# A change to a kernel

A Trainium2 kernel in raw Bass. Each change is traced through the code before it is run; then its result is given, and at the end why.

## The inputs

From the reference program:

~~~python
kernel_name = 'mk_early_fusion_d1_tok_img768_r4_19c204'
~~~

The reference program's inputs, by name, type and shape:

~~~text
x: float32 [16, 3, 96, 96]
txt: float32 [16, 77, 192]
L0_tok_proj_w: float32 [192, 768]
L0_tok_proj_b: float32 [192]
L0_attn_w_qkv: float32 [192, 576]
L0_attn_b_qkv: float32 [576]
L0_attn_scale: float32 [12]
L0_attn_w_proj: float32 [192, 192]
L0_attn_b_proj: float32 [192]
L0_ffn_posembed: float32 [16, 192]
L0_ffn_pos_w: float32 [192, 192]
L0_ffn_pos_b: float32 [192]
L0_ffn_gate_w: float32 [192, 192]
L0_ffn_gate_b: float32 [192]
L0_ffn_eg_w: float32 [16, 96, 192]
L0_ffn_eu_w: float32 [16, 96, 192]
L0_ffn_ed_w: float32 [16, 192, 192]
L0_ffn_sg_w: float32 [192, 384]
L0_ffn_su_w: float32 [192, 384]
L0_ffn_sd_w: float32 [384, 192]
L0_ffn_ln_g: float32 [192]
L0_ffn_ln_b: float32 [192]
L0_ffn_m1_w: float32 [192, 192]
L0_ffn_m1_b: float32 [192]
L0_ffn_m2_w: float32 [192, 192]
L0_ffn_m2_b: float32 [192]
~~~

## The kernel

This version passes the check below. Parts that the changes do not touch are left out, as marked.

~~~python
from contextlib import ExitStack
import concourse.bass as bass
from concourse import mybir
F32 = mybir.dt.float32
BF16 = mybir.dt.bfloat16
U16 = mybir.dt.uint16
U8 = mybir.dt.uint8
ALU = mybir.AluOpType
ACT = mybir.ActivationFunctionType
AX_X = mybir.AxisListType.X
IMAGES, CHANNELS, SIDE, PATCH = 16, 3, 96, 16
PATCHES = (SIDE // PATCH) ** 2
TEXT = 77
TOK = PATCHES + TEXT
TOKENS = IMAGES * TOK
PDIM = CHANNELS * PATCH * PATCH
PCH = PDIM // 128
D = 192
HALF = D // 2
HEADS, DH = 12, 16
HG = HEADS // 4
EXPERTS = 16
TOP = D // 2
ROUNDS = TOP // 8
SHARED = 2 * D
GRP = 4
BPT = EXPERTS // GRP
COLS = GRP * TOP
TILE = 128
OCT = 16
PER = TILE // OCT
LO, HI = 16, D // 16
TILES = TOKENS // TILE
REST = TOKENS - TILES * TILE
PACK = TILE // REST
BANDS = EXPERTS // PACK
assert REST == OCT and PACK == PER
KINDS = 2 * PER + 1
LOW_P = 32
REST_UNITS = SHARED // D + BANDS
UNITS = EXPERTS + SHARED // D
# ... lines 42 to 44 left out
def build(nc, patches, txt, w_patch, b_patch, w_qk, scale, w_v, w_o, pos_t, w_pos, w_gate, b_gate, w_shared,
          w_sdown, w_exp, w_down, w_m1, w_m2, cols, ident_in, place_in, code_in, mask_in, out):
    tok_d = nc.dram_tensor("tok_d", [TOKENS, D], F32, kind="Internal").ap()
    norm_d = nc.dram_tensor("norm_d", [TOKENS, D], F32, kind="Internal").ap()
    normt_d = nc.dram_tensor("normt_d", [HALF, 2, TOKENS], F32, kind="Internal").ap()
    digit_d = nc.dram_tensor("digit_d", [2, 2, 2, TILE, COLS], BF16, kind="Internal").ap()
    with ExitStack() as ctx:
        def sb(name, shape, dt=F32):
            return ctx.enter_context(nc.sbuf_tensor(name, shape, dt))
        def sem(name):
            return ctx.enter_context(nc.semaphore(name))
        ident = sb("ident", [128, 128])
        wgate = sb("wgate", [HALF + 1, 2, EXPERTS, D])
        wshared = sb("wshared", [HALF, 2, 4, D])
        wsdown = sb("wsdown", [HALF, 4, D])
        wexp = sb("wexp", [TOP, EXPERTS, 2 * D])
        wdown = sb("wdown", [HALF, EXPERTS, 2, D])
# ... lines 62 to 67 left out
        powers = sb("powers", [128, 8])
        codef = sb("codef", [128, 2, 128])
        ps = ctx.enter_context(nc.psum_tensor("ps", [128, 8, 512], F32))
# ... lines 71 to 78 left out
def attention(nc, patches, txt, w_patch, b_patch, w_qk, scale, w_v, w_o, pos_t, w_pos, w_gate, b_gate, mask_in,
              tok_d, norm_d, normt_d, ident, wgate, gatew, pe_col, powers, ps, late, late_in, early_consts):
    with ExitStack() as ctx:
        def sb(name, shape, dt=F32):
            return ctx.enter_context(nc.sbuf_tensor(name, shape, dt))
# ... lines 84 to 132 left out
        x_turned, xt_ready = sem("x_turned"), sem("xt_ready")
# ... lines 134 to 180 left out
        def _(sp):
# ... lines 182 to 206 left out
            def slot(k, par, a, b, c):
                if a is not None and among(a + 2):
                    load_patches(a + 2, par)
                if a is not None and among(a + 1):
                    load_text(a + 1, 1 - par)
                if c is not None:
                    sp.wait_ge(h2_ready, c + 1)
                    steady(sp)
                    sp.dma_start(tok_d[bass.ds(c * TOK, TOK), :], h2[:]).then_inc(tok_out, 16)
                    sp.wait_ge(hs_ready, c + 1)
                    steady(sp)
                    sp.dma_start(norm_d[bass.ds(c * TOK, TOK), :], hs[:]).then_inc(norm_out, 16)
                    sp.wait_ge(hst_ready, c + 1)
                    steady(sp)
                    sp.dma_start(normt_d[:, :, bass.ds(c * TOK, TOK)], hst[:]).then_inc(normt_out, 16)
# ... lines 222 to 227 left out
        def _(pool):
# ... lines 229 to 236 left out
            def slot(k, par, a, b, c):
                if a is not None:
                    spread(a, 0, var1, ve1, rstd1, mv)
                if c is not None:
                    spread(c, 1, var2, ve2, rstd2, mv2)
                if a is not None:
                    pool.wait_ge(normed, a + 1)
                    steady(pool)
                    nc.gpsimd.tensor_copy(hkept[:, par, :], h[:, par, :]).then_inc(kept, 1)
            slots(pool, slot)
        @block.scalar
        def _(act):
# ... lines 249 to 263 left out
            def slot(k, par, a, b, c):
# ... lines 265 to 297 left out
        def _(dve):
# ... lines 299 to 321 left out
            def slot(k, par, a, b, c):
# ... lines 323 to 373 left out
        def _(pe):
# ... lines 375 to 415 left out
            def slot(k, par, a, b, c):
# ... lines 417 to 472 left out
            embed(0, 0)
            slots(pe, slot)
FINAL_ACT = {1: 0, 3: 1, 5: 2, 8: 3, 12: 4}
# ... lines 476 to 481 stand in the diff
    return first + [(2 + GRP * m + j, GRP * m + j, None) for j in range(GRP)]
def unit_spots(m):
    n = len(units_of(m))
    return [3 + 3 * j for j in range(n)] if n == 4 else [2 + 2 * j for j in range(n)]
def gate_spots():
    return {3: (0, 0), 6: (0, 1), 11: (1, 0), 14: (1, 1)}
# ... lines 488 to 493 stand in the diff
    dcode = sb("dcode", [TILE, 2, 2, 2, COLS], BF16)
    rows = sb("rows", [128, 2, OCT, COLS], BF16)
    codew = sb("codew", [128, 2, 128], BF16)
    code = sb("code", [TILE, 4, 2, COLS], BF16)
    ntop = sb("ntop", [TILE, 2, GRP])
    esum = sb("esum", [TILE, 2, GRP])
    einv = sb("einv", [TILE, 2, GRP])
# ... lines 501 to 504 left out
    xw = sb("xw", [TILE, GRP, TOP])
    xwt = sb("xwt", [TOP, GRP, TILE])
# ... lines 507 to 510 left out
    hid = sb("hid", [HALF, 2, 2, TILE])
    nt_gate = sb("nt_gate", [HALF + 1, 2, TILE])
    nt_mlp = sb("nt_mlp", [HALF, 2, TILE])
    nt_rest = sb("nt_rest", [HALF, 2, REST])
    nt_packed = sb("nt_packed", [HALF + 1, 2, BANDS, PACK, REST])
    hr = sb("hr", [HALF, OCT, LO])
    rest = sb("rest", [HALF, OCT, LO])
    parts = sb("parts", [HALF, OCT, 3, LO], BF16)
    table = sb("table", [128, OCT, 3, TILE], BF16)
    resid = sb("resid", [TILE, D])
# ... lines 521 to 527 left out
    fin = sb("fin", [TILE, D])
    nt_gate_in, nt_mlp_in, hr_in, resid_in = sem("nt_gate_in"), sem("nt_mlp_in"), sem("hr_in"), sem("resid_in")
    b_ones, b_codew = sem("b_ones"), sem("b_codew")
    gated, keys_ready = sem("gated"), sem("keys_ready")
    chain = sem("chain")
    plain = sem("plain")
    ranked, coded, digits_out, rows_in = sem("ranked"), sem("coded"), sem("digits_out"), sem("rows_in")
    inverted = sem("inverted")
# ... lines 536 to 539 left out
    looked, looked_out, picked_ready, placed = sem("looked"), sem("looked_out"), sem("picked_ready"), sem("placed")
    scaled, weighted, x_turned, xwt_ready = sem("scaled"), sem("weighted"), sem("x_turned"), sem("xwt_ready")
    gate_up, activated, half_hidden = sem("gate_up"), sem("activated"), sem("half_hidden")
    hidden, downed, biased = sem("hidden"), sem("downed"), sem("biased")
    y_out, mean_ready, squared, var_ready, rstd_ready = (sem("y_out"), sem("mean_ready"), sem("squared"),
# ... lines 545 to 547 left out
    m1_done, st1_ready, m2_done, m2_out, fin_ready = (sem("m1_done"), sem("st1_ready"), sem("m2_done"),
                                                      sem("m2_out"), sem("fin_ready"))
    out_done = sem("out_done")
    nt_rest_in, packed = sem("nt_rest_in"), sem("packed")
    passed = sem("passed")
    TABLE = 16 * PER
    def steady(eng):
# ... lines 555 to 624 stand in the diff
                sp.wait_ge(digits_out, 16 * n + 16)
                steady(sp)
                if not isinstance(n, int) or n >= 2:
                    sp.wait_ge(code_done, OCT * n - OCT)
                    steady(sp)
# ... lines 630 to 649 stand in the diff
            nc.vector.memset(nt_gate[HALF:HALF + 1, :, :], 1.0).then_inc(b_ones, 1)
            nc.vector.memset(st1[HALF:HALF + 1, :, :], 2.0).then_inc(b_ones, 1)
            nc.vector.memset(nt_packed[HALF:HALF + 1], 1.0).then_inc(b_ones, 1)
# ... lines 653 to 663 stand in the diff
                    two = [2 * pair, 2 * pair + 1]
                    for r in range(ROUNDS):
                        at = slice(8 * r, 8 * r + 8)
# ... lines 667 to 679 stand in the diff
                    found.then_inc(chain, 1)
                    done += 1
                    dve.wait_ge(chain, done)
                    if pair < many // 2 - 1:
# ... lines 684 to 690 stand in the diff
                        nc.vector.tensor_scalar(digits[:, par, 1, 0:many * TOP], src, LO - 1, None, ALU.bitwise_and).then_inc(ranked, 1)
                    dve.sem_clear(chain)
            slots(dve, slot)
# ... lines 694 to 707 stand in the diff
                if not isinstance(n, int) or n >= 2:
                    act.wait_ge(digits_out, 16 * n - 16)
                w = experts_of(n) * TOP
                nc.scalar.activation(dcode[:, par, :, 1, 0:w], digits[:, par, :, 0:w], ACT.Copy).then_inc(plain, 1)
            def exponentials(n, par, e):
                if e == 0 and (not isinstance(n, int) or n >= 2):
                    act.wait_ge(weighted, n - 1)
# ... lines 715 to 718 left out
            def code_out(n, o, first):
                act.wait_ge(code_done, OCT * n + o + 1)
                if not first or o >= 4:
                    act.wait_ge(picked_ready, OCT * n + o - 3)
# ... lines 723 to 733 stand in the diff
                    if mlp or o >= 4:
                        act.wait_ge(picked_ready, OCT * n + o - 3)
                    w = experts_of(n) * TOP
                    nc.scalar.activation(looked_s[:, o % 4, 0:w], ps[:, LOOK_B + o % 2, 0:w], ACT.Copy).then_inc(looked_out, 1)
                    if o + 2 < OCT:
# ... lines 739 to 765 stand in the diff
                    nc.scalar.activation(gu_s[:, u % 2], gu, ACT.Copy).then_inc(activated, 1)
                else:
                    nc.scalar.activation(tanh_s[:, u % 2, :, 0:width], gu[:, 0, :, 0:width], ACT.Tanh, scale=0.5)
                    for a in range(2):
                        ins = nc.scalar.activation(gu_s[:, u % 2, a, :, 0:width], gu[:, a, :, 0:width], ACT.Copy)
                    ins.then_inc(activated, 1)
            def scale_out(n, par):
                act.wait_ge(placed, OCT * n + OCT)
                act.wait_ge(inverted, n + 1)
                if not isinstance(n, int) or n >= 1:
                    act.wait_ge(weighted, n)
                for e in range(experts_of(n)):
                    ins = nc.scalar.activation(xs[:, e, :], ps[:, XG_B, e * TOP:(e + 1) * TOP], ACT.Copy,
# ... lines 779 to 785 stand in the diff
            def final(t, step):
                if step == 0:
                    act.wait_ge(mean_ready, t + 1)
                    nc.scalar.activation(ysq[:], y[:], ACT.Square, bias=st[:, 1:2], accum_out=st[:, 2:3]).then_inc(squared, 1)
                if step == 1:
                    act.wait_ge(shift_ready, t + 1)
                    nc.scalar.activation(yn[:], y[:], ACT.Identity, scale=st[:, 4:5], bias=st[:, 5:6]).then_inc(yn_ready, 1)
                if step == 2:
                    act.wait_ge(y_turned, t + 1)
                    for k in range(2):
                        ins = nc.scalar.activation(zt[:, k, :], ps[0:HALF, MISC_B, k * TILE:(k + 1) * TILE], ACT.Identity,
                                                   scale=colv[:, 2 + k:3 + k], bias=colv[:, 4 + k:5 + k])
                    ins.then_inc(zt_ready, 1)
                if step == 3:
                    act.wait_ge(m1_done, t + 1)
                    for k in range(2):
                        ins = nc.scalar.activation(st1[0:HALF, k, :], ps[0:HALF, MISC_B, (2 + k) * TILE:(3 + k) * TILE],
                                                   ACT.Identity, bias=colv[:, k:k + 1])
                    ins.then_inc(biased, 1)
                    act.wait_ge(biased, t + 1)
                    steady(act)
                    nc.scalar.activation(zt[:], st1[0:HALF], ACT.Tanh, scale=0.5).then_inc(tanh_ready, 1)
                if step == 4:
                    act.wait_ge(m2_done, t + 1)
                    if not (isinstance(t, int) and t == 0):
# ... lines 811 to 835 stand in the diff
        @block.gpsimd
        def _(pool):
            def split_part(t, step):
                if step == 0:
                    pool.wait_ge(hr_in, 16 * PER * t + 16 * PER)
# ... lines 841 to 844 left out
                    nc.gpsimd.tensor_copy(parts[:, :, 0, :], hr[:]).then_inc(rounded, 1)
                if step == 1:
                    pool.wait_ge(rounded, 3 * t + 1)
                    nc.gpsimd.tensor_tensor(rest[:], hr[:], parts[:, :, 0, :], ALU.subtract).then_inc(rounded, 1)
                if step == 2:
                    pool.wait_ge(rounded, 3 * t + 2)
                    steady(pool)
                    nc.gpsimd.tensor_copy(parts[:, :, 1, :], rest[:]).then_inc(rounded, 1)
# ... lines 853 to 867 stand in the diff
                for k in range(2):
                    t_ap, p_ap = nt_rest[:, k, :], pe_col[:, k, :]
                    nc.gpsimd.tensor_tensor(
                        nt_packed[0:HALF, k].rearrange("p b e j -> p (b e) j"),
                        bass.AP(tensor=t_ap.tensor, offset=t_ap.offset, ap=[list(t_ap.ap[0]), [0, EXPERTS], [1, REST]]),
                        bass.AP(tensor=p_ap.tensor, offset=p_ap.offset, ap=[list(p_ap.ap[0]), [1, EXPERTS], [0, REST]]),
                        ALU.mult).then_inc(packed, 1)
            def square(n, par):
                pool.wait_ge(plain, n + 1)
                w = slice(0, experts_of(n) * TOP)
# ... lines 878 to 890 stand in the diff
                        pool.wait_ge(placed, OCT * n + o - 3)
# ... lines 892 to 905 stand in the diff
                    pool.wait_ge(x_turned, n)
                e = slice(0, experts_of(n))
                nc.gpsimd.tensor_tensor(xw[:, e], xs[:, e], ew[:, par, e], ALU.mult).then_inc(weighted, 1)
            def final(t, step):
                if step == 0:
                    pool.wait_ge(y_out, t + 1)
                    steady(pool)
                    nc.gpsimd.tensor_scalar(st[:, 1:2], st[:, 0:1], -1.0 / D, 0.0, ALU.mult, ALU.add).then_inc(mean_ready, 1)
                if step == 1:
# ... lines 915 to 918 left out
                    nc.gpsimd.tensor_tensor(st[:, 4:5], st[:, 3:4], powers[:, 0:1], ALU.pow).then_inc(rstd_ready, 1)
# ... lines 920 to 926 left out
                if step == 3:
                    pool.wait_ge(m2_out, t + 1)
                    pool.wait_ge(resid_in, 16 * t + 16)
                    if not (isinstance(t, int) and t == 0):
                        pool.wait_ge(out_done, 16 * t)
                    r = slice(0, REST if is_rest(t) else TILE)
# ... lines 933 to 960 stand in the diff
                                           start=(k == 0), stop=(k == 1))
# ... lines 962 to 968 stand in the diff
                                               gatew[0:HALF + k, k, :], start=(k == 0), stop=(k == 1))
                ins.then_inc(gated, 1)
            def make_code(n, par, o, first):
                if not (first and o == 0):
                    pe.wait_ge(code_ready, OCT * n + o)
# ... lines 974 to 978 left out
            def first_codes(n, par, o):
                if o == 0:
                    pe.wait_ge(rows_in, 32 * n + 32)
                make_code(n, par, o, isinstance(n, int) and n == 0)
            def look(n, o, first):
                w = slice(0, experts_of(n) * TOP)
                pe.wait_ge(code_ready, OCT * n + o + 1)
                if not (first and o < 2):
                    pe.wait_ge(looked_out, OCT * n + o - 1)
# ... lines 988 to 990 left out
                ins.then_inc(looked, 1)
            def put(n, o, first):
                if o == 0 and not first:
                    pe.wait_ge(scaled, n)
                pe.wait_ge(picked_ready, OCT * n + o + 1)
# ... lines 996 to 1070 stand in the diff
                    pe.wait_ge(yn_ready, t + 1)
                    for k in range(2):
                        ins = nc.tensor.transpose(ps[0:HALF, MISC_B, k * TILE:(k + 1) * TILE], yn[:, k * HALF:(k + 1) * HALF], ident[:])
                    ins.then_inc(y_turned, 1)
                if step == 1:
                    pe.wait_ge(zt_ready, t + 1)
                    for c in range(2):
                        for k in range(2):
                            ins = nc.tensor.matmul(ps[0:HALF, MISC_B, (2 + c) * TILE:(3 + c) * TILE],
                                                   wm1[:, k, c * HALF:(c + 1) * HALF], zt[:, k, :], start=(k == 0), stop=(k == 1))
                    ins.then_inc(m1_done, 1)
                if step == 2:
                    pe.wait_ge(st1_ready, t + 1)
                    for k in range(2):
                        ins = nc.tensor.matmul(ps[:, MISC_B, 0:D], st1[0:HALF + k, k, :], wm2[0:HALF + k, k, :],
# ... lines 1086 to 1099 stand in the diff
                    look(n, o, not mlp)
                    if o == 1 and mlp:
                        turn_x(n - 1, t, g)
                    if o + 2 < OCT:
                        make_code(n, par, o + 2, False)
                    if o >= 3:
                        put(n, o - 3, not mlp)
                    if o in gates:
# ... lines 1108 to 1126 stand in the diff
                put(n, OCT - 2, False)
                if more:
                    first_codes(n + 1, 1 - par, 1)
                put(n, OCT - 1, False)
                for (u, e, half), spot in zip(units, spots):
                    if spot + 2 >= OCT:
# ... lines 1133 to 1157 stand in the diff
    import numpy as np
    import concourse.bacc as _bacc
    from concourse import mybir as _mybir
# ... lines 1161 to 1186 left out
    for a, n in enumerate((HI, LO)):
        for c in range(PER * n):
            at = LOW_P * a + c // n
# ... lines 1190 to 1216 left out
~~~

## The check

Each version is built for the chip and then run in the instruction-level simulator with its race detector on. The run must end, and the outputs must be finite and agree with the reference within bounds. A version can fail by a data race, a semaphore race, a deadlock, NaN or inf, wrong values, a read of memory that it has not written, or a refusal by the build. The simulator fills memory that was never written with NaN and refuses most reads of bytes that still belong to an earlier tile.

## Change 1, to the kernel above

~~~diff
--- before.py
+++ after.py
@@ -476,6 +476,8 @@
 FINAL_PE = {4: 0, 7: 1, 11: 2}
 FINAL_POOL = {0: 0, 2: 1, 9: 2, 13: 3}
 PREPARE = 9
+REST_LIST = [(0, None, 0), (1, None, 1), (2, "band", 0), (3, "band", 1)]
+assert len(REST_LIST) == REST_UNITS
 MISC_B, LOOK_B, XG_B, GU_B, Y_B, CODE_B = 0, 1, 3, 4, 5, 6
 def units_of(m):
     first = [(0, None, 0), (1, None, 1)] if m == 0 else []
@@ -488,6 +490,7 @@
 def experts(nc, sb, sem, tok_d, norm_d, normt_d, digit_d, out, ident, wgate, gatew, pe_col, wshared, wsdown, wexp, wdown,
             wm1, wm2, colv, place, powers, codef, ps):
     keys = sb("keys", [TILE, BPT, GRP, D])
+    keys_rest = sb("keys_rest", [TILE, BANDS, D])
     vals = sb("vals", [TILE, 2, GRP, TOP])
     idx = sb("idx", [TILE, 2, GRP, TOP], U16)
     digits = sb("digits", [TILE, 2, 2, COLS], U16)
@@ -555,70 +558,84 @@
         eng.sem_inc(passed, 1)
     def slots(eng, slot):
         slot(0, 0, False)
-        slot(0, 1, True)
-        slot(0, 2, True)
-        with eng.Fori(0, TILES - 2) as t:
+        for g in range(3):
+            slot(1, g, True)
+        with eng.Fori(1, TILES - 1) as t:
             slot(t, 3, True)
             for g in range(3):
                 slot(t + 1, g, True)
-        slot(TILES - 2, 3, True)
+        slot(TILES - 1, 3, True)
         for g in range(BPT):
-            slot(TILES - 1, g, True)
-        slot(TILES, 0, True)
+            slot(TILES, g, True)
+    def is_rest(t):
+        return isinstance(t, int) and t == 0
     def last_tile(t):
-        return isinstance(t, int) and t == TILES - 1
-    def is_rest(t):
         return isinstance(t, int) and t == TILES
+    def last_block(n):
+        return isinstance(n, int) and n == BPT * TILES
+    def parity(t, g):
+        return 0 if is_rest(t) else (g + 1) % 2
+    def block_no(t, g):
+        return 0 if is_rest(t) else BPT * (t - 1) + g + 1
+    def units_before(t):
+        return 0 if is_rest(t) else REST_UNITS + UNITS * (t - 1)
+    def pairs_before(t, g):
+        return 0 if is_rest(t) else BANDS // 2 + 2 * (BPT * (t - 1) + g)
     def experts_of(n):
-        return BANDS if isinstance(n, int) and n == TILES * BPT else GRP
+        return BANDS if isinstance(n, int) and n == 0 else GRP
+    def start(t):
+        return TILES * TILE if is_rest(t) else (t - 1) * TILE
+    def mlps(t, g):
+        m = (g - 1) % BPT
+        tm = t if g else t - 1
+        if is_rest(tm):
+            return tm, REST_LIST, unit_spots(3)
+        return tm, units_of(m), unit_spots(m)
     def gates_of(t, g):
-        if g % 2 == 0 or last_tile(t):
-            return {3: (0, 0)} if last_tile(t) and g == 1 else {}
+        if is_rest(t) or g % 2 == 0 or last_tile(t):
+            return {}
         return {o: (g - 1 + b, pair) for o, (b, pair) in gate_spots().items()}
     def gated_before(t, g):
-        if is_rest(t):
-            return 2 * BPT * TILES + 1
-        return 2 * BPT * t + 2 * BPT + ((1 if last_tile(t) else 4) if g in (2, 3) else 0)
+        return pairs_before(t + 1, 0) + (4 if g in (2, 3) and not last_tile(t) else 0)
     with nc.Block() as block:
         @block.sync
         def _(sp):
+            def load_tokens(t):
+                for j in range(PER):
+                    first = start(t) + (0 if is_rest(t) else j * OCT)
+                    sp.dma_start(hr[HI * j:HI * (j + 1), :, :],
+                                 norm_d[bass.ds(first, OCT), :].rearrange("o (hi lo) -> hi o lo", lo=LO)).then_inc(hr_in, 16)
             def load_gate(t):
-                sp.dma_start(nt_gate[0:HALF, :, :], normt_d[:, :, bass.ds(t * TILE, TILE)]).then_inc(nt_gate_in, 16)
-                for j in range(PER):
-                    src = norm_d[bass.ds(t * TILE + j * OCT, OCT), :].rearrange("o (hi lo) -> hi o lo", lo=LO)
-                    sp.dma_start(hr[HI * j:HI * (j + 1), :, :], src).then_inc(hr_in, 16)
-            def load_rest():
-                for j in range(PER):
-                    src = norm_d[TILES * TILE:TOKENS, :].rearrange("o (hi lo) -> hi o lo", lo=LO)
-                    sp.dma_start(hr[HI * j:HI * (j + 1), :, :], src).then_inc(hr_in, 16)
+                sp.dma_start(nt_gate[0:HALF, :, :], normt_d[:, :, bass.ds(start(t), TILE)]).then_inc(nt_gate_in, 16)
             def load_mlp(t):
-                sp.dma_start(nt_mlp[:], normt_d[:, :, bass.ds(t * TILE, TILE)]).then_inc(nt_mlp_in, 16)
+                sp.dma_start(nt_mlp[:], normt_d[:, :, bass.ds(start(t), TILE)]).then_inc(nt_mlp_in, 16)
             def build_table(t, part):
                 sp.wait_ge(split, t + 1)
-                if not (isinstance(t, int) and t == 0):
-                    sp.wait_ge(looked, OCT * BPT * t - OCT // 2 * (1 - part))
+                if not is_rest(t):
+                    sp.wait_ge(looked, OCT * block_no(t, 0) - OCT // 2 * (1 - part))
                 steady(sp)
                 octs = slice(OCT // 2 * part, OCT // 2 * (part + 1))
                 for j in range(PER):
                     sp.dma_start(table[HI * j:HI * (j + 1), octs, :, LO * j:LO * (j + 1)].rearrange("p o s l -> p (o s) l"),
                                  parts[HI * j:HI * (j + 1), octs].rearrange("p o s l -> p (o s) l")).then_inc(table_in[part], 16)
-            load_gate(0)
-            load_mlp(0)
             sp.dma_start(nt_rest[:], normt_d[:, :, TILES * TILE:TOKENS]).then_inc(nt_rest_in, 16)
+            load_tokens(0)
+            load_gate(1)
+            load_mlp(1)
+            sp.dma_start(resid[0:REST, :], tok_d[TILES * TILE:TOKENS, :]).then_inc(resid_in, 16)
             sp.wait_ge(b_ones, 5)
             build_table(0, 0)
             build_table(0, 1)
+            load_tokens(1)
             def slot(t, g, mlp):
-                n, par = t * BPT + g, g % 2
-                if g == 1:
-                    sp.wait_ge(gated, 2 * BPT * t + 2 * BPT)
+                n, par = block_no(t, g), parity(t, g)
+                if g == 1 and not last_tile(t):
+                    sp.wait_ge(gated, pairs_before(t + 1, 0))
                     steady(sp)
                     sp.wait_ge(split, t + 1)
                     steady(sp)
-                    if last_tile(t):
-                        load_rest()
-                    else:
-                        load_gate(t + 1)
+                    load_gate(t + 1)
+                    load_tokens(t + 1)
                 sp.wait_ge(coded, n + 1)
                 steady(sp)
                 sp.dma_start(digit_d[par].rearrange("a k p c -> p a k c"), dcode[:, par]).then_inc(digits_out, 16)
@@ -630,20 +647,21 @@
                 for a in range(2):
                     sp.dma_start(rows[LOW_P * a:LOW_P * a + 2 * PER, par, :, :],
                                  digit_d[par, a].rearrange("k (t o) c -> (k t) o c", o=OCT)).then_inc(rows_in, 16)
-                if g == 0 and mlp:
+                if is_rest(t):
+                    build_table(1, 0)
+                elif g == 0:
                     build_table(t, 1)
                 if g == 2 and not last_tile(t):
-                    sp.wait_ge(gate_up, UNITS * t + 2)
+                    sp.wait_ge(gate_up, units_before(t) + 2)
                     steady(sp)
                     load_mlp(t + 1)
                 if g == 3:
                     sp.wait_ge(fin_ready, t)
                     steady(sp)
-                    sp.dma_start(resid[:], tok_d[bass.ds(t * TILE, TILE), :]).then_inc(resid_in, 16)
-                    build_table(t + 1, 0)
+                    sp.dma_start(resid[:], tok_d[bass.ds(start(t), TILE), :]).then_inc(resid_in, 16)
+                    if not last_tile(t):
+                        build_table(t + 1, 0)
             slots(sp, slot)
-            sp.wait_ge(fin_ready, TILES)
-            sp.dma_start(resid[0:REST, :], tok_d[TILES * TILE:TOKENS, :]).then_inc(resid_in, 16)
             sp.wait_ge(out_done, 16 * TILES + 16)
         @block.vector
         def _(dve):
@@ -653,11 +671,12 @@
             nc.vector.memset(rows[:], 1.0).then_inc(b_ones, 1)
             nc.vector.memset(table[:], 0.0).then_inc(b_ones, 1)
             def slot(t, g, mlp):
-                n, par = t * BPT + g, g % 2
+                n, par = block_no(t, g), parity(t, g)
                 many = experts_of(n)
+                from_keys = keys_rest if is_rest(t) else keys[:, g]
                 for pair in range(many // 2):
-                    dve.wait_ge(keys_ready, 2 * n + pair + 1)
-                    if pair == 0 and mlp:
+                    dve.wait_ge(keys_ready, pairs_before(t, g) + pair + 1)
+                    if pair == 0 and not (isinstance(n, int) and n < 2):
                         dve.wait_ge(weights_ready, n - 1)
                     steady(dve)
                     done = 0
@@ -667,13 +686,13 @@
                         for x, e in enumerate(two):
                             if r:
                                 dve.wait_ge(chain, done - 1 + x)
-                            nc.vector.max(vals[:, par, e, at], keys[:, g, e, :]).then_inc(chain, 1)
+                            nc.vector.max(vals[:, par, e, at], from_keys[:, e, :]).then_inc(chain, 1)
                         done += 2
                         for x, e in enumerate(two):
                             dve.wait_ge(chain, done - 1 + x)
-                            found = nc.vector.max_index(idx[:, par, e, at], vals[:, par, e, at], keys[:, g, e, :])
+                            found = nc.vector.max_index(idx[:, par, e, at], vals[:, par, e, at], from_keys[:, e, :])
                             if r < ROUNDS - 1:
-                                nc.vector.match_replace(keys[:, g, e, :], vals[:, par, e, at], keys[:, g, e, :],
+                                nc.vector.match_replace(from_keys[:, e, :], vals[:, par, e, at], from_keys[:, e, :],
                                                         NEG).then_inc(chain, 1)
                         if r < ROUNDS - 1:
                             done += 2
@@ -684,7 +703,7 @@
                         nc.vector.drain()
                     else:
                         nc.vector.tensor_scalar(ntop[:, par, 0:many], vals[:, par, 0:many, 0], -1.0, None, ALU.mult)
-                        if mlp:
+                        if not (isinstance(n, int) and n < 2):
                             dve.wait_ge(plain, n - 1)
                         src = idx[:, par, 0:many].rearrange("p e r -> p (e r)")
                         nc.vector.tensor_scalar(digits[:, par, 0, 0:many * TOP], src, 4, None, ALU.logical_shift_right)
@@ -694,14 +713,14 @@
         @block.scalar
         def _(act):
             def keys_out(t, g, pair):
-                act.wait_ge(gated, 2 * (t * BPT + g) + pair + 1)
-                nc.scalar.activation(keys[:, g, 2 * pair:2 * pair + 2, :],
+                act.wait_ge(gated, pairs_before(t, g) + pair + 1)
+                nc.scalar.activation(keys_rest[:] if is_rest(t) else keys[:, g, 2 * pair:2 * pair + 2, :],
                                      ps[:, MISC_B, 0:2 * D].rearrange("p (e f) -> p e f", e=2),
                                      ACT.Copy).then_inc(keys_ready, 1)
-            def turned_out(n, bank=MISC_B):
+            def turned_out(n):
                 many = experts_of(n)
                 act.wait_ge(x_turned, n + 1)
-                nc.scalar.activation(xwt[:, 0:many], ps[0:TOP, bank, 0:many * TILE].rearrange("p (e j) -> p e j", e=many),
+                nc.scalar.activation(xwt[:, 0:many], ps[0:TOP, MISC_B, 0:many * TILE].rearrange("p (e j) -> p e j", e=many),
                                      ACT.Copy).then_inc(xwt_ready, 1)
             def prepare(n, par):
                 act.wait_ge(ranked, n + 1)
@@ -723,11 +742,8 @@
                 w = experts_of(n) * TOP
                 nc.scalar.activation(code[:, o % 4, :, 0:w], ps[:, CODE_B:CODE_B + 2, 0:w], ACT.Relu).then_inc(code_ready, 1)
             def slot(t, g, mlp):
-                n, par = t * BPT + g, g % 2
-                m = (g - 1) % BPT
-                tm = t if g else t - 1
-                units = units_of(m) if mlp else []
-                spots = unit_spots(m)
+                n, par = block_no(t, g), parity(t, g)
+                tm, units, spots = mlps(t, g) if mlp else (None, [], [])
                 gates = gates_of(t, g)
                 for o in range(OCT):
                     act.wait_ge(looked, OCT * n + o + 1)
@@ -739,27 +755,28 @@
                         code_out(n, o + 2, not mlp)
                     if o == 1 and mlp:
                         turned_out(n - 1)
-                    if o == PREPARE and not is_rest(t):
+                    if o == PREPARE and not last_block(n):
                         prepare(n + 1, 1 - par)
-                    if o > PREPARE and o - PREPARE <= experts_of(n + 1) and not is_rest(t):
+                    if o > PREPARE and o - PREPARE <= GRP and not last_block(n):
                         exponentials(n + 1, 1 - par, o - PREPARE - 1)
                     if o in gates:
                         keys_out(t + 1, *gates[o])
                     for (u, e, half), spot in zip(units, spots):
                         if spot == o:
                             activate(tm, u, e)
-                    if g == 2 and o in FINAL_ACT and not (isinstance(t, int) and t == 0):
+                    if g == 2 and o in FINAL_ACT:
                         final(t - 1, FINAL_ACT[o])
-                if not is_rest(t):
+                if not last_block(n):
                     code_out(n + 1, 0, False)
                     code_out(n + 1, 1, False)
                 scale_out(n, par)
-                if mlp and m == BPT - 1:
+                if mlp and g == 0:
                     y_taken(tm)
-            def activate(tm, u, e, width=TILE):
-                act.wait_ge(gate_up, UNITS * tm + u + 1)
-                if u >= 2 or not isinstance(tm, int):
-                    act.wait_ge(hidden, UNITS * tm + u - 1 if u else UNITS * tm)
+            def activate(tm, u, e):
+                width = REST if is_rest(tm) and e is None else TILE
+                act.wait_ge(gate_up, units_before(tm) + u + 1)
+                if u >= 2 or not is_rest(tm):
+                    act.wait_ge(hidden, units_before(tm) + u - 1)
                 gu = ps[0:HALF, GU_B, :].rearrange("p (a c j) -> p a c j", a=2, c=2)
                 if width == TILE:
                     nc.scalar.activation(tanh_s[:, u % 2], gu[:, 0], ACT.Tanh, scale=0.5)
@@ -779,7 +796,7 @@
                                                scale=einv[:, par, e:e + 1])
                 ins.then_inc(scaled, 1)
             def y_taken(t):
-                act.wait_ge(downed, UNITS * t + (REST_UNITS if is_rest(t) else UNITS))
+                act.wait_ge(downed, units_before(t + 1))
                 if not (isinstance(t, int) and t == 0):
                     act.wait_ge(yn_ready, t)
                 nc.scalar.activation(y[:], ps[:, Y_B, 0:D], ACT.Copy, scale=0.5, accum_out=st[:, 0:1]).then_inc(y_out, 1)
@@ -811,25 +828,19 @@
                         act.wait_ge(fin_ready, t)
                     nc.scalar.activation(m2s[:], ps[:, MISC_B, 0:D], ACT.Copy, scale=0.5).then_inc(m2_out, 1)
             nc.scalar.activation(codew[:], codef[:], ACT.Copy).then_inc(b_codew, 1)
+            keys_out(0, 0, 0)
             for g in range(BPT):
                 for pair in range(2):
-                    keys_out(0, g, pair)
+                    keys_out(1, g, pair)
             prepare(0, 0)
-            for e in range(GRP):
+            for e in range(BANDS):
                 exponentials(0, 0, e)
             code_out(0, 0, True)
             code_out(0, 1, True)
             slots(act, slot)
-            activate(TILES, 0, None, REST)
-            final(TILES - 1, 0)
-            activate(TILES, 1, None, REST)
-            final(TILES - 1, 1)
-            turned_out(TILES * BPT, LOOK_B)
-            final(TILES - 1, 2)
-            activate(TILES, 2, None)
-            final(TILES - 1, 3)
-            activate(TILES, 3, None)
-            final(TILES - 1, 4)
+            turned_out(BPT * TILES)
+            for u, e, half in units_of(BPT - 1):
+                activate(TILES, u, e)
             y_taken(TILES)
             for step in range(5):
                 final(TILES, step)
@@ -853,15 +864,17 @@
                 if step == 3:
                     pool.wait_ge(rounded, 3 * t + 3)
                     nc.gpsimd.tensor_tensor(parts[:, :, 2, :], rest[:], parts[:, :, 1, :], ALU.subtract).then_inc(split, 1)
-            def hide(tm, u, width=TILE):
-                pool.wait_ge(activated, UNITS * tm + u + 1)
-                if u >= 2 or not isinstance(tm, int):
-                    pool.wait_ge(downed, UNITS * tm + u - 1 if u else UNITS * tm)
+            def hide(tm, u, e):
+                width = REST if is_rest(tm) and e is None else TILE
+                before = units_before(tm) + u
+                pool.wait_ge(activated, before + 1)
+                if u >= 2 or not is_rest(tm):
+                    pool.wait_ge(downed, before - 1)
                 w = slice(0, width)
                 nc.gpsimd.tensor_tensor(prod_s[:, u % 2, :, w], gu_s[:, u % 2, 0, :, w], gu_s[:, u % 2, 1, :, w], ALU.mult).then_inc(half_hidden, 1)
-                pool.wait_ge(half_hidden, 2 * UNITS * tm + 2 * u + 1)
+                pool.wait_ge(half_hidden, 2 * before + 1)
                 nc.gpsimd.tensor_tensor(turned_s[:, u % 2, :, w], prod_s[:, u % 2, :, w], tanh_s[:, u % 2, :, w], ALU.mult).then_inc(half_hidden, 1)
-                pool.wait_ge(half_hidden, 2 * UNITS * tm + 2 * u + 2)
+                pool.wait_ge(half_hidden, 2 * before + 2)
                 nc.gpsimd.tensor_tensor(hid[:, u % 2, :, w], prod_s[:, u % 2, :, w], turned_s[:, u % 2, :, w], ALU.add).then_inc(hidden, 1)
             def pack():
                 pool.wait_ge(nt_rest_in, 16)
@@ -878,13 +891,11 @@
                 nc.gpsimd.tensor_tensor(dcode[:, par, :, 0, w], dcode[:, par, :, 1, w], dcode[:, par, :, 1, w],
                                         ALU.mult).then_inc(coded, 1)
             def slot(t, g, mlp):
-                n, par = t * BPT + g, g % 2
-                m = (g - 1) % BPT
-                tm = t if g else t - 1
-                units = units_of(m) if mlp else []
-                spots = unit_spots(m)
+                n, par = block_no(t, g), parity(t, g)
+                tm, units, spots = mlps(t, g) if mlp else (None, [], [])
                 pool.wait_ge(weights_ready, n + 1)
-                nc.gpsimd.tensor_tensor(einv[:, par, :], esum[:, par, :], powers[:, 4:8], ALU.pow).then_inc(inverted, 1)
+                many = experts_of(n)
+                nc.gpsimd.tensor_tensor(einv[:, par, 0:many], esum[:, par, 0:many], powers[:, 4:4 + many], ALU.pow).then_inc(inverted, 1)
                 for o in range(OCT):
                     pool.wait_ge(looked_out, OCT * n + o + 1)
                     if mlp or o >= 4:
@@ -892,14 +903,14 @@
                     w = slice(0, experts_of(n) * TOP)
                     nc.gpsimd.tensor_tensor(picked[:, o % 4, w], looked_s[:, o % 4, w], code[:, o % 4, 1, w],
                                             ALU.mult).then_inc(picked_ready, 1)
-                    if o == PREPARE and not is_rest(t):
+                    if o == PREPARE and not last_block(n):
                         square(n + 1, 1 - par)
                     for (u, e, half), spot in zip(units, spots):
                         if spot == o:
-                            hide(tm, u)
-                    if g == 3 and o in (1, 3, 5, 7):
+                            hide(tm, u, e)
+                    if (g == 3 and not last_tile(t) or is_rest(t)) and o in (1, 3, 5, 7):
                         split_part(t + 1, o // 2)
-                    if g == 2 and mlp and o in FINAL_POOL and not (isinstance(t, int) and t == 0):
+                    if g == 2 and o in FINAL_POOL:
                         final(t - 1, FINAL_POOL[o])
                 pool.wait_ge(scaled, n + 1)
                 if mlp:
@@ -933,28 +944,20 @@
                     nc.gpsimd.tensor_tensor(fin[r], m2s[r], resid[r], ALU.add).then_inc(fin_ready, 1)
                     pool.wait_ge(fin_ready, t + 1)
                     rows_out = REST if is_rest(t) else TILE
-                    pool.dma_start(out[bass.ds(t * TILE, rows_out), :], fin[0:rows_out, :]).then_inc(out_done, 16)
+                    pool.dma_start(out[bass.ds(start(t), rows_out), :], fin[0:rows_out, :]).then_inc(out_done, 16)
+            pack()
             for step in range(4):
                 split_part(0, step)
             square(0, 0)
-            pack()
             slots(pool, slot)
-            final(TILES - 1, 0)
-            hide(TILES, 0, REST)
-            final(TILES - 1, 1)
-            hide(TILES, 1, REST)
-            hide(TILES, 2)
-            final(TILES - 1, 2)
-            hide(TILES, 3)
-            final(TILES - 1, 3)
+            for u, e, half in units_of(BPT - 1):
+                hide(TILES, u, e)
             for step in range(4):
                 final(TILES, step)
         @block.tensor
         def _(pe):
             def gate(t, g, pair):
-                before = 2 * (t * BPT + g) + pair
-                if not isinstance(before, int) or before:
-                    pe.wait_ge(keys_ready, before)
+                pe.wait_ge(keys_ready, pairs_before(t, g) + pair)
                 for k in range(2):
                     ins = nc.tensor.matmul(ps[:, MISC_B, 0:2 * D], nt_gate[0:HALF + k, k, :],
                                            wgate[0:HALF + k, k, GRP * g + 2 * pair:GRP * g + 2 * pair + 2, :],
@@ -962,7 +965,6 @@
                 ins.then_inc(gated, 1)
             def gate_rest():
                 pe.wait_ge(packed, 2)
-                pe.wait_ge(keys_ready, 2 * BPT * TILES)
                 for band in range(BANDS):
                     for k in range(2):
                         ins = nc.tensor.matmul(ps[:, MISC_B, band * D:(band + 1) * D], nt_packed[0:HALF + k, k, band],
@@ -996,75 +998,58 @@
                 w = slice(0, experts_of(n) * TOP)
                 nc.tensor.matmul(ps[:, XG_B, w], place[:, OCT - 1 - o:OCT - 1 - o + TILE], picked[:, o % 4, w],
                                  start=(o == 0), stop=(o == OCT - 1)).then_inc(placed, 1)
-            def turn_rest():
-                pe.wait_ge(weighted, TILES * BPT + 1)
-                for e in range(BANDS):
-                    ins = nc.tensor.transpose(ps[0:TOP, LOOK_B, e * TILE:(e + 1) * TILE], xw[:, e, :], ident[:])
-                ins.then_inc(x_turned, 1)
-            def up_rest(u):
-                pe.wait_ge(activated, UNITS * TILES + u)
-                band = u - 2
-                if band >= 0:
-                    pe.wait_ge(xwt_ready, BPT * TILES + 1)
-                for a in range(2):
-                    for c in range(2):
-                        at = (2 * a + c) * TILE
-                        if band < 0:
-                            for k in range(2):
-                                ins = nc.tensor.matmul(ps[0:HALF, GU_B, at:at + REST], wshared[:, k, 2 * a + u, c * HALF:(c + 1) * HALF],
-                                                       nt_rest[:, k, :], start=(k == 0), stop=(k == 1))
-                        else:
-                            for e in range(PACK):
-                                own = slice(e * REST, (e + 1) * REST)
-                                ins = nc.tensor.matmul(ps[0:HALF, GU_B, at + e * REST:at + (e + 1) * REST],
-                                                       wexp[:, band * PACK + e, a * D + c * HALF:a * D + (c + 1) * HALF],
-                                                       xwt[:, band, own], start=True, stop=True)
-                ins.then_inc(gate_up, 1)
-            def down_rest(u):
-                if u == 0:
-                    pe.wait_ge(y_out, TILES)
-                pe.wait_ge(hidden, UNITS * TILES + u + 1)
-                band = u - 2
-                for e in range(PACK if band >= 0 else 1):
-                    for c in range(2):
-                        w = wsdown[:, 2 * u + c, :] if band < 0 else wdown[:, band * PACK + e, c, :]
-                        ins = nc.tensor.matmul(ps[0:REST, Y_B, 0:D], hid[:, u % 2, c, e * REST:(e + 1) * REST], w,
-                                               start=(u == 0 and c == 0), stop=(u == REST_UNITS - 1 and e == PACK - 1 and c == 1))
-                ins.then_inc(downed, 1)
             def turn_x(n, t, g):
                 pe.wait_ge(keys_ready, gated_before(t, g))
-                if g == 3 and not (isinstance(t, int) and t == 0):
+                if g == 3:
                     pe.wait_ge(m2_out, t)
                 pe.wait_ge(weighted, n + 1)
-                for e in range(GRP):
+                for e in range(experts_of(n)):
                     ins = nc.tensor.transpose(ps[0:TOP, MISC_B, e * TILE:(e + 1) * TILE], xw[:, e, :], ident[:])
                 ins.then_inc(x_turned, 1)
             def up(tm, u, e, half):
-                if e is None and half == 0:
-                    pe.wait_ge(nt_mlp_in, 16 * tm + 16)
-                if e is not None and (e % GRP == 0):
-                    pe.wait_ge(xwt_ready, BPT * tm + e // GRP + 1)
-                if u or not isinstance(tm, int):
-                    pe.wait_ge(activated, UNITS * tm + u)
+                rest = is_rest(tm)
+                if e is None and half == 0 and not rest:
+                    pe.wait_ge(nt_mlp_in, 16 * tm)
+                if e == "band":
+                    pe.wait_ge(xwt_ready, 1)
+                elif e is not None and (e % GRP == 0):
+                    pe.wait_ge(xwt_ready, block_no(tm, e // GRP) + 1)
+                if u or not rest:
+                    pe.wait_ge(activated, units_before(tm) + u)
                 for a in range(2):
                     for c in range(2):
-                        dst = ps[0:HALF, GU_B, (2 * a + c) * TILE:(2 * a + c + 1) * TILE]
+                        wide = REST if rest and e is None else TILE
+                        dst = ps[0:HALF, GU_B, (2 * a + c) * TILE:(2 * a + c) * TILE + wide]
                         if e is None:
                             for k in range(2):
-                                ins = nc.tensor.matmul(dst, wshared[:, k, 2 * a + half, c * HALF:(c + 1) * HALF], nt_mlp[:, k, :],
-                                                       start=(k == 0), stop=(k == 1))
+                                ins = nc.tensor.matmul(dst, wshared[:, k, 2 * a + half, c * HALF:(c + 1) * HALF],
+                                                       (nt_rest if rest else nt_mlp)[:, k, :], start=(k == 0), stop=(k == 1))
+                        elif e == "band":
+                            for x in range(PACK):
+                                own = slice(x * REST, (x + 1) * REST)
+                                ins = nc.tensor.matmul(dst[:, own],
+                                                       wexp[:, half * PACK + x, a * D + c * HALF:a * D + (c + 1) * HALF],
+                                                       xwt[:, half, own], start=True, stop=True)
                         else:
                             at = a * D + c * HALF
                             ins = nc.tensor.matmul(dst, wexp[:, e, at:at + HALF], xwt[:, e % GRP, :], start=True, stop=True)
                 ins.then_inc(gate_up, 1)
             def down(tm, u, e, half):
-                if u == 0:
+                rest = is_rest(tm)
+                if u == 0 and not rest:
                     pe.wait_ge(y_out, tm)
-                pe.wait_ge(hidden, UNITS * tm + u + 1)
-                for c in range(2):
-                    w = wsdown[:, 2 * half + c, :] if e is None else wdown[:, e, c, :]
-                    ins = nc.tensor.matmul(ps[:, Y_B, 0:D], hid[:, u % 2, c, :], w, start=(u == 0 and c == 0),
-                                           stop=(u == UNITS - 1 and c == 1))
+                pe.wait_ge(hidden, units_before(tm) + u + 1)
+                last_u = (REST_UNITS if rest else UNITS) - 1
+                many = PACK if e == "band" else 1
+                for x in range(many):
+                    for c in range(2):
+                        if e is None:
+                            w = wsdown[:, 2 * half + c, :]
+                        else:
+                            w = wdown[:, half * PACK + x if rest else e, c, :]
+                        own = slice(x * REST, (x + 1) * REST) if rest else slice(0, TILE)
+                        ins = nc.tensor.matmul(ps[0:REST if rest else TILE, Y_B, 0:D], hid[:, u % 2, c, own], w,
+                                               start=(u == 0 and c == 0), stop=(u == last_u and x == many - 1 and c == 1))
                 ins.then_inc(downed, 1)
             def final(t, step):
                 if step == 0:
@@ -1086,14 +1071,11 @@
                                                start=(k == 0), stop=(k == 1))
                     ins.then_inc(m2_done, 1)
             def slot(t, g, mlp):
-                n, par = t * BPT + g, g % 2
-                m = (g - 1) % BPT
-                tm = t if g else t - 1
-                units = units_of(m) if mlp else []
-                spots = unit_spots(m)
+                n, par = block_no(t, g), parity(t, g)
+                tm, units, spots = mlps(t, g) if mlp else (None, [], [])
                 gates = gates_of(t, g)
                 if g == 1 and not last_tile(t):
-                    pe.wait_ge(nt_gate_in, 16 * (t + 1) + 16)
+                    pe.wait_ge(nt_gate_in, 16 * (t + 1))
                 for o in range(OCT):
                     if g == 0 and o in (0, OCT // 2):
                         pe.wait_ge(table_in[1 if o else 0], TABLE * t + TABLE)
@@ -1108,19 +1090,15 @@
                         gb, pair = gates[o]
                         if gb == g - 1 and pair == 0 and mlp:
                             pe.wait_ge(xwt_ready, n)
-                        if last_tile(t):
-                            pe.wait_ge(xwt_ready, n)
-                            gate_rest()
-                        else:
-                            gate(t + 1, gb, pair)
+                        gate(t + 1, gb, pair)
                     for (u, e, half), spot in zip(units, spots):
                         if spot == o:
                             up(tm, u, e, half)
                         if spot + 2 == o:
                             down(tm, u, e, half)
-                    if g == 2 and o in FINAL_PE and not (isinstance(t, int) and t == 0):
+                    if g == 2 and o in FINAL_PE:
                         final(t - 1, FINAL_PE[o])
-                more = not is_rest(t)
+                more = not last_block(n)
                 if more:
                     first_codes(n + 1, 1 - par, 0)
                 put(n, OCT - 3, False)
@@ -1133,25 +1111,21 @@
                         down(tm, u, e, half)
             pe.wait_ge(b_ones, 5)
             pe.wait_ge(b_codew, 1)
+            gate_rest()
             pe.wait_ge(nt_gate_in, 16)
             for g in range(BPT):
                 for pair in range(2):
-                    gate(0, g, pair)
+                    gate(1, g, pair)
             first_codes(0, 0, 0)
             first_codes(0, 0, 1)
             slots(pe, slot)
-            up_rest(0)
-            up_rest(1)
-            down_rest(0)
-            final(TILES - 1, 0)
-            down_rest(1)
-            turn_rest()
-            final(TILES - 1, 1)
-            up_rest(2)
-            up_rest(3)
-            down_rest(2)
-            final(TILES - 1, 2)
-            down_rest(3)
+            turn_x(BPT * TILES, TILES, 3)
+            last_units = units_of(BPT - 1)
+            for j, unit in enumerate(last_units):
+                up(TILES, *unit)
+                if j:
+                    down(TILES, *last_units[j - 1])
+            down(TILES, *last_units[-1])
             for step in range(3):
                 final(TILES, step)
 def kernel(**inputs):
~~~

### Trace

**Step 1. Hunks in order.**
- `REST_LIST` and its assert name the four rest units.
- `keys_rest` is a new SBUF buffer, [128, 2, 192] fp32.
- `slots` and the helpers (`block_no`, `parity`, `units_before`, `pairs_before`, `start`, `mlps`) put the rest tile first as t = 0, block 0.
- sync: loads are split into `load_tokens`/`load_gate`/`load_mlp`; `table`, `resid` and `hr` are loaded in the new order.
- vector: reads `keys_rest` for block 0, and the wait thresholds change.
- scalar: `keys_out`, `activate`, `y_taken`, prologue and tail.
- gpsimd: `hide`, width of `einv`, timing of `split_part`, `pack` first, tail.
- tensor: `gate`, `gate_rest`, `up`, `down`, `turn_x`, prologue and tail. Banks are MISC_B 0, GU_B 4 and Y_B 5.

**Step 2. Constants and loop.** TOK = 113, TOKENS = 1808, TILES = 14, REST = 16, PACK = 8, BANDS = 2, REST_UNITS = 4, UNITS = 18. The slots run (0,0), (1,0..2), then t = 1..12 in the loop, then (13,3), (14,0..3). Blocks are 0, 1, 2, 3, then (1,3) = 4, (2,0) = 5, and (14,3) = 56. `last_block` tests 56. Parity is 0, 1, 0, 1, 0, and (2,0) gives 1. It alternates, so the numbering closes.

**Step 3. Keys and gates.** `pairs_before` gives 0 for rest, 1 for (1,0), 9 for (2,0) and 113 for (15,0). `gate_rest` writes bank 0 columns 0:384. `keys_out(0,0,0)` waits `gated` 1 and fills all of `keys_rest`. `gate(1,0,0)` waits `keys_ready` 1, so bank 0 is free. In slot (1,1), `turn_x` waits for 9 and the gates at o = 3, 6, 11, 14 follow, the first behind `xwt_ready` n. Except at the last tile, in slots (t,2) and (t,3) the value is four higher, matching the four gates of g = 1. For the final `turn_x(56, 14, 3)`, 113 and `m2_out` 14 are both reached, since finals 0..13 have run. No deadlock here.

**Step 4. Can the table loads block?** `load_tokens(0)` raises `hr_in` to 128, and the prologue `build_table` calls wait `split` 1. `load_tokens(1)` follows, so `hr` is overwritten only after its last read. In slot 0 `split_part(1)` raises `split` to 2. `build_table(1,0)` waits `looked` 16·1−8 = 8, which frees octs 0..7, and in (1,0) part 1 waits `looked` 16. PE waits `table_in[0]` 256 at (1,0), o = 0, and part 1 at o = 8. At t = 6, g = 3, `build_table(7,0)` waits 16·25−8 = 392, inside block 24. The waits can all be met. The wait in front of the `parts` write is left out.

**Step 5. Units.** In slot (1,0) the rest units stand at spots 3, 6, 9, 12, and the first band waits `xwt_ready` 1, given by `turned_out(0)`. `units_before` is 0, 4, 22. `y_taken(0)` waits `downed` 4, and `down(1, u=0)` waits `y_out` 1. `hide` at tile 1 starts from `activated` 5 with `downed` 3, so the two-deep buffers hold. `nt_mlp_in` 16 for tile 1 is `load_mlp(1)`; its refill waits `gate_up` 6.

**Step 6. Residual and output.** The first `resid` load brings 16 rows and `final(0)` waits 16. Slot (1,3) waits `fin_ready` 1 before loading tile 1. `out_done` ends at 15·16 = 240, equal to `16 * TILES + 16`.

**Step 7. Which bytes did the rest block formerly inherit?** Block 0 has `experts_of` = 2, so w = 192. `prepare` writes `dcode[:, par, :, 1, 0:w]` and `square` writes `dcode[:, par, :, 0, w]`: columns 0..191 of 384. Sync then issues `sp.dma_start(digit_d[par]..., dcode[:, par])` over all 384 columns. Formerly the rest block was 56 with parity 0, after full blocks had filled columns 192..383. Now it is the first write of parity 0, so those columns hold nothing written under that name. Could a memset cover them? `b_ones` is waited for at 5, and the five printed increments are `nt_gate`, `st1`, `nt_packed`, `rows` and `table`. None is `dcode`. The code multiplies' operand slices are left out, so whether the values reach a matmul cannot be told, but the DMA itself reads them, and the copy to `rows` moves them on.

**Step 8. Same question for PSUM.** `down` for rest writes `ps[0:REST if rest else TILE, Y_B, 0:D]`, partitions 0..15 only. `y_taken(0)` still reads `ps[:, Y_B, 0:D]`, all 128. Formerly fourteen full tiles had written the bank. Now only the attention phase can have, and its banks are in left-out lines; token-major results there have 113 rows, so rows 113..127 are doubtful. The Trainium skill's PSUM page says bytes a matmul does not write keep their old data, so nothing fills rows 16..127. If they are NaN, `yn` carries them into the transposes against `ident`.

**Step 9. Other narrow reads.** `einv` is narrowed to `0:many`, matching `esum`. `xw`, `xs` and `xwt` are used over 0:many. `put` places into all 128 partitions, so block 0's transposes read written rows. `activate` with width 16 matches `up`'s REST-wide output, and the bands fill all 128 columns. `hid[..., own]` for shared units is 0:16, written. `fin[r]` is limited to 16 rows. These close.

**Step 10. Weighing.** Ordering and counts hold in every trip tried. Moving the narrow block to the front exposes two full-width readers. The `dcode` DMA comes first, on every schedule, before slot 0 does any lookup; the Y_B read comes at the end of slot (1,0). The forecast is a read of never-written memory, with NaN as the alternative label for the same cause. A pass would need the simulator to tolerate the dead columns and the attention phase to have covered bank 5.

Verdict before the run: it reads memory that it has not written, or goes out of bounds (chance of passing: 20 in 100).

### Result

The version read memory that it had not written, or went out of bounds.

~~~text
RuntimeError: Attempt to read data for sbuf tensor dcode (id: 63) accessed memory that's potentially conflicting with
  - patch (line 83, 
~~~

## Trying a fix

Step 7 found it: the refused read of `dcode` is the full-width DMA to `digit_d` in block 0, and `patch` is presumably an earlier tile's name; the message is cut there. Both digit DMAs need width `w`. Step 8's `Y_B` rows 16 to 127 are the same slip, mended by a zero fill.

~~~diff
--- before.py
+++ after.py
@@ -639,5 +639,7 @@
                 sp.wait_ge(coded, n + 1)
                 steady(sp)
-                sp.dma_start(digit_d[par].rearrange("a k p c -> p a k c"), dcode[:, par]).then_inc(digits_out, 16)
+                w = experts_of(n) * TOP
+                sp.dma_start(digit_d[par, :, :, :, 0:w].rearrange("a k p c -> p a k c"),
+                             dcode[:, par, :, :, 0:w]).then_inc(digits_out, 16)
                 sp.wait_ge(digits_out, 16 * n + 16)
                 steady(sp)
@@ -646,6 +648,6 @@
                     steady(sp)
                 for a in range(2):
-                    sp.dma_start(rows[LOW_P * a:LOW_P * a + 2 * PER, par, :, :],
-                                 digit_d[par, a].rearrange("k (t o) c -> (k t) o c", o=OCT)).then_inc(rows_in, 16)
+                    sp.dma_start(rows[LOW_P * a:LOW_P * a + 2 * PER, par, :, 0:w],
+                                 digit_d[par, a, :, :, 0:w].rearrange("k (t o) c -> (k t) o c", o=OCT)).then_inc(rows_in, 16)
                 if is_rest(t):
                     build_table(1, 0)
@@ -666,4 +668,5 @@
         @block.vector
         def _(dve):
+            nc.vector.memset(ps[:, Y_B, 0:D], 0.0)
             nc.vector.memset(nt_gate[HALF:HALF + 1, :, :], 1.0).then_inc(b_ones, 1)
             nc.vector.memset(st1[HALF:HALF + 1, :, :], 2.0).then_inc(b_ones, 1)
~~~

Block 0 now moves only the 192 columns it wrote, and `rows` keeps its memset value elsewhere. The `Y_B` memset precedes the five counted ones on the same queue, so no threshold changes and the tensor engine's `b_ones` wait stands between it and the first `down`. Zero rows stay finite if the left-out variance line adds an epsilon. Risks are the access pattern of the narrowed DMAs and another hidden narrow read; a pass is more likely than not. Chance of passing: 72 in 100.

The patched version passed the check.

The pass confirms that the narrow digit DMAs remove the refused read; it was not run on a chip. The patch cures the fault: block 0 moves no column that it has not written. It adds no wait and gives up no part of the change. No run tested the `Y_B` memset alone, so its need is unproven. The forecast's epsilon is a guess at a left-out line.

## Why change 1 failed

The rule that decides the case, no read of bytes that still belong to an earlier tile, comes from the check. Before the change the rest block was number 56, and full blocks of its parity had already filled the buffer.

A chip would likely only copy stale bytes: `code_out` and `put` take `0:w`, `look` defines the same slice though its matmul is not printed, and block 2 rewrites parity 0 at full width before its own use. `make_code` is partly left out, but a matmul keeps its output columns apart. So, as far as the printed lines show, only the checker objects to the digit read (not run on a chip).

The trace in hindsight. The forecast was right, and by the true cause. Step 7 decided it, and it holds. The recount agrees, for example 113 key pairs, 392 for `build_table(7,0)` and 240 for `out_done`. Step 4 left the wait before the `parts` write open, and step 7 left the code multiply's slices open, both because lines are not printed. Step 8's full-width read of `Y_B` was a second suspicion resting partly on unseen attention banks. The runs do not settle it: the first stopped at `dcode`, and the patched version zeroes columns `0:D` of that bank together with the other edits. That memset stands ahead of the five counted ones on the same engine, so the threshold of 5 on `b_ones` stays.

To carry over. When a partial-width block moves from last to first in a loop over reused buffers, compare the width of every reader of those buffers, DMAs and PSUM evacuations included, with all that has been written by then: by that first block, by a memset, or by an earlier phase that used the same tensor.
